# A change to a kernel

A Trainium2 kernel in raw Bass. Each change is traced through the code before it is run; then its result is given, and at the end why.

## The inputs

The reference program's inputs, by name, type and shape:

~~~text
L0_attn_x: float32 [8, 256, 128]
L0_attn_Wq: float32 [1024, 128]
L0_attn_Wk: float32 [1024, 128]
L0_attn_Wv: float32 [2048, 128]
L0_attn_Wb: float32 [16, 128]
L0_attn_Wa: float32 [16, 128]
L0_attn_A_log: float32 [16]
L0_attn_dt_bias: float32 [16]
L0_attn_Wo: float32 [128, 2048]
L0_attn_conv_q: float32 [1024, 4]
L0_attn_conv_k: float32 [1024, 4]
L0_attn_conv_v: float32 [2048, 4]
L0_ffn_weight: float32 [128, 128]
L1_attn_wq: float32 [128, 128]
L1_attn_wk: float32 [32, 128]
L1_attn_wv: float32 [32, 128]
L1_attn_wo: float32 [128, 128]
L1_ffn_Wr: float32 [8, 128]
L1_ffn_Wg: float32 [8, 512, 128]
L1_ffn_Wu: float32 [8, 512, 128]
L1_ffn_Wd: float32 [8, 128, 512]
~~~

## The kernel

This version passes the check below. Parts that the changes do not touch are left out, as marked.

~~~python
import concourse.bass as bass
from concourse import mybir
from contextlib import ExitStack
F32 = mybir.dt.float32
BF16 = mybir.dt.bfloat16
ALU = mybir.AluOpType
ACT = mybir.ActivationFunctionType
AX = mybir.AxisListType
NB, T, D = 8, 256, 128
H, DK, DV = 16, 64, 128
NE, DFF = 8, 512
NP = NB // 2
NT = 16
GH = 2
NG = H // GH
NJ = GH * 4
# ... lines 17 to 27 stand in the diff
        def sem(name):
            return ctx.enter_context(nc.semaphore(name))
        bank = [ctx.enter_context(nc.psum_tensor(f"bank{i}", [128, 512], F32)) for i in range(8)]
        X = sb("X", [128, NT, 128])
        ident = sb("ident", [128, 128])
        identb = sb("identb", [128, 128], BF16)
        emask = sb("emask", [128, 256])
        emaskb = sb("emaskb", [128, 2, 128], BF16)
        lmask = sb("lmask", [128, 2, 64])
        sel = sb("sel", [128, 30])
        wab = sb("wab", [128, 96])
        cst = sb("cst", [128, 1])
        nh = sb("nh", [128, 8])
        conv = sb("conv", [128, 32, 4])
        acst = sb("acst", [128, 5])
        WQ = sb("WQ", [128, 6144])
        wqkv = WQ[:, 0:4096]
        wo = WQ[:, 4096:6144].rearrange("p (h d) -> p h d", h=H)
        SM = sb("SM", [128, 6405])
        gB, gE = SM[96:112, 3072:3584], SM[96:112, 3584:4096]
        gx, gl, gc, gn, reset = (SM[0:80, o:o + 512] for o in (3072, 3584, 4096, 4608, 5120))
        TT = SM[:, 5888:6400].rearrange("p (t m) -> p t m", t=16)
        CS = SM[:, 5632:5888].rearrange("p (q k h) -> p q k h", q=NP, k=4)
        gate = SM[0:80, 6400:6405]
# ... lines 52 to 63 left out
        bmask = sb("bmask", [128, 64])
        idle = sb("idle", [128, 512], BF16)
        ones = sb("ones", [128, 32])
# ... lines 67 to 77 left out
        xT = sb("xnT", [128, 3, 512])
        xn = sb("xn", [128, 4, 128])
# ... lines 80 to 87 stand in the diff
        awk = W2[:, 1024:1280].rearrange("p (x c) -> p x c", x=2)
        awv, wr = W2[:, 1280:1312], W2[:, 1312:1320]
        tri = W2[:, 1320:1448].rearrange("p (t a b) -> p t a b", t=2, a=8)
# ... lines 91 to 99 stand in the diff
        QT = [SM[:, o:o + 1024].bitcast(BF16).rearrange("p (x m t) -> p x m t", x=2, m=4) for o in (2048, 3072)]
# ... lines 101 to 109 left out
        RG = [et[:, 0, :], et[:, 1, :], qb[:, 0, :], qb[:, 1, :]]
        CMP = flat(XP[:, :, :])[:, 0:256].rearrange("p (t a b) -> p t a b", t=4, a=8)
        CM2 = flat(XP[:, :, :])[:, 256:512].rearrange("p (t a b) -> p t a b", t=4, a=8)
# ... lines 113 to 122 stand in the diff
        s_nst, s_nag, s_nvar, s_nrs, s_nxn, s_ntr, s_nxT = (
            sem(f"s_n{n}") for n in ("st", "ag", "var", "rs", "xn", "tr", "xT"))
        s_kproj, s_kcopy, s_ktap, s_kconv, s_ktanh, s_kfin, s_ksq, s_ksel = (
            sem(f"s_k{n}") for n in ("proj", "copy", "tap", "conv", "tanh", "fin", "sq", "sel"))
        s_vproj, s_vcopy, s_vtap, s_vconv, s_vtanh, s_vfin, s_vtr, s_vV = (
            sem(f"s_v{n}") for n in ("proj", "copy", "tap", "conv", "tanh", "fin", "tr", "V"))
        s_gab, s_gd, s_ga, s_gn, s_gl, s_gs = (sem(f"s_g{n}") for n in ("ab", "d", "a", "n", "l", "s"))
        s_cst, s_cs, s_mk, s_gk, s_exp, s_am = (sem(f"s_{n}") for n in ("cst", "cs", "mk", "gk", "exp", "am"))
        s_bi, s_su, s_tt, s_i0, s_iy, s_ix, s_ia, s_ip, s_ib, s_ic, s_in, s_id, s_yfd, s_yfo, s_yfc = (
            sem(f"s_{n}") for n in ("bi", "su", "tt", "i0", "iy", "ix", "ia", "ip", "ib", "ic", "in", "id", "yfd", "yfo", "yfc"))
        s_bo = [sem(f"s_bo{a}") for a in range(4)]
        s_u1p, s_u1, s_v2p, s_v2, s_u2p, s_u2 = (sem(f"s_{n}") for n in ("u1p", "u1", "v2p", "v2", "u2p", "u2"))
        s_o, s_osq, s_ot, s_ms, s_mt, s_r1, s_r2, s_wo, s_x = (
            sem(f"s_{n}") for n in ("o", "osq", "ot", "ms", "mt", "r1", "r2", "wo", "x"))
        s_sgn, s_sgp, s_sgx = sem("s_sgn"), sem("s_sgp"), sem("s_sgx")
        s_one = sem("s_one")
        (s_ak, s_akv, s_akb, s_aq, s_a1, s_ay, s_a2, s_ad, s_bm, s_bx, s_tp, s_cm, s_ct, s_cq, s_de, s_dx, s_sm, s_dv, s_dc,
# ... lines 140 to 146 stand in the diff
        def squares_of(t):
# ... lines 148 to 171 left out
        NORMS = [(a, p, 4 * p, 4, xT[:, p % 3, :]) for a, p in
# ... lines 173 to 178 left out
        NI = {(a, i): k for k, (a, i, _, _, _) in enumerate(NORMS)}
# ... lines 180 to 198 left out
        STEPS += [("turn", k) for k in range(4)] + [("exp", a) for a in range(6)] + [("sum", 0), ("exp", 6), ("pv", 0)]
        STEPS += [("exp", a) for a in range(7, 12)] + [("sum", 1), ("pv", 1), ("fin", 0)]
        DSTEPS = [(0, g, 0) for g in range(4)] + [(1, g, t) for g in range(4) for t in range(2)]
# ... lines 202 to 212 stand in the diff
            q, i = (it - SH * ch) // NA, (it - SH * ch) % NA
            return (q,) + STEPS[i] if 0 <= q < NP and i < len(STEPS) else (0, "none", 0)
        USE5 = []
# ... lines 216 to 223 stand in the diff
                    USE5.append((kind, 2 * q + ch, k))
            if it in NORM_AT:
                USE5.append(NORM_AT[it])
# ... lines 227 to 230 left out
        def read5(use):
# ... lines 232 to 243 stand in the diff
        @block.sync
        def _(e):
            e.dma_start(X[:, :, :], x_d.rearrange("b (c p) d -> p (b c) d", p=128)).then_inc(l_x, 16)
            e.dma_start(ident[:, :], ident_d).then_inc(l_id, 16)
            e.dma_start(conv[:, :, :], conv_d).then_inc(l_cv, 16)
            e.dma_start(wqkv, wqkv_d).then_inc(l_wq, 16)
# ... lines 250 to 262 stand in the diff
                    e.dma_start(ahead[p, :, :, k, :], gn[32 * k + 32:32 * k + 48, :].rearrange("h (b t) -> h b t", b=2)).then_inc(s_row, 16)
                e.wait_ge(s_row, 32 * p + 32)
            def spread(n, i):
# ... lines 266 to 268 left out
                if i < 4:
                    e.dma_start(EX[:, i, :], ahead[p, h:h + 1, i // 2, :, :].rearrange("o k t -> o (k t)").to_broadcast([128, 512])).then_inc(s_ring[i // 4], 16)
                else:
                    e.dma_start(EX[:, i, :].rearrange("p (x t) -> p x t", x=4),
                                ahead[p, h:h + 1, :, :, 128:256].rearrange("o b k t -> o (b k) t").to_broadcast([128, 4, 128])).then_inc(s_ring[i // 4], 16)
# ... lines 274 to 285 left out
            def weights():
                e.wait_ge(s_gk, 3 * (NN - 2))
                for dst, src in ((flat(awq), awq_d), (flat(awk), awk_d), (awv, awv_d), (wr, wr_d), (flat(tri), tri_d), (amask, amask_d),
                                 (flat(awo), awo_d)):
                    e.dma_start(dst, src).then_inc(l_aw, 16)
# ... lines 291 to 296 stand in the diff
                    for i in range(6):
                        spread(n + 1, i)
# ... lines 299 to 313 stand in the diff
            def norm(key, b, free, value):
                i = NI[key]
                _, _, _, w, _ = NORMS[i]
                e.wait_ge(s_nxn, i + 1)
                if i != 1:
                    e.wait_ge(free, value)
                if i:
                    e.wait_ge(s_nxT, i)
                for k in range(w):
                    ins = e.transpose(b[:, k * 128:(k + 1) * 128], xn[:, k, :], ident[:, :])
                ins.then_inc(s_ntr, 1)
            def gap_wait(s):
# ... lines 326 to 328 left out
                key = gap(s, "norm")
# ... lines 330 to 568 left out
            def att(ch, it):
                q, kind, k = step(it, ch)
# ... lines 571 to 667 left out
            def router(p):
                x = xT[:, (p + 1) % 2, :]
                e.wait_ge(s_nxT, NI["ex", p] + 1)
                e.wait_ge(*free5(("router", p)))
# ... lines 672 to 724 stand in the diff
                first, n = MORE[s] if s in MORE else (0, 0)
# ... lines 726 to 791 left out
        def _(e):
            def norm(key):
                i = NI[key]
                _, _, _, w, home = NORMS[i]
                e.wait_ge(s_ntr, i + 1)
                b = bank[0] if i != 1 and i <= NI["at", 0] else bank[5]
                return e.activation(home[:, 0:w * 128], b[:, 0:w * 128], ACT.Copy).then_inc(s_nxT, 1)
# ... lines 799 to 903 left out
            for t in range(NK0):
# ... lines 905 to 915 left out
                if t == 13:
                    norm(("l0", 1))
                if t == NK0 - 2:
                    lengths1(0)
# ... lines 920 to 926 stand in the diff
            exp(0, 0)
            exp(0, 1)
            def split1(q, ch, i):
# ... lines 930 to 936 left out
                e.activation(ab[ch][f % 2].bitcast(BF16)[:, 0:512], kb[ch] if i == 0 else bankP(q, ch)[:, :], ACT.Copy).then_inc(s_a1[ch], 1)
# ... lines 938 to 941 left out
            def att(ch, it):
                q, kind, k = step(it, ch)
# ... lines 944 to 950 left out
                elif kind == "exp":
# ... lines 952 to 954 left out
                        e.wait_ge(s_dv[ch], 2 * q + 1)
# ... lines 956 to 976 stand in the diff
                    norm(NORM_AT[it])
# ... lines 978 to 1033 left out
        def _(e):
            def norm(key, part=0):
                i = NI[key]
                _, _, t0, w, _ = NORMS[i]
                if part == 2:
                    pass
                elif key[0] == "sg":
                    e.wait_ge(s_x, 8 * NG * (key[1] + 1))
                elif key[0] == "at":
                    e.wait_ge(s_sgx, key[1] + 1)
                s = st[:, i % 2, :]
                st6, mv, rs = (s[:, o:o + k * 4].rearrange("p (k w) -> p k w", k=4) for o, k in ((0, 6), (24, 2), (32, 2)))
                if part < 2:
                    for k in range(w):
                        ins = e.bn_stats(st6[:, k, :], X[:, t0 + k, :])
                    ins.then_inc(s_nst, 1)
                if part == 1:
                    return
                e.wait_ge(s_nst, i + 1)
                for k in range(w):
                    ins = e.bn_aggr(mv[:, k, :], st6[:, k, :])
                ins.then_inc(s_nag, 1)
                e.wait_ge(s_nag, i + 1)
                e.tensor_scalar(rs[:, 0:w, 0], mv[:, 0:w, 1], 1e-5, None, ALU.add).then_inc(s_nvar, 1)
            def norm2(key):
                i = NI[key]
                _, _, t0, w, _ = NORMS[i]
                s = st[:, i % 2, :]
                mv, rs = (s[:, o:o + k * 4].rearrange("p (k w) -> p k w", k=4) for o, k in ((24, 2), (32, 2)))
# ... lines 1063 to 1068 stand in the diff
            def k2(t):
# ... lines 1070 to 1072 left out
            def tap(c, y, ct, s_c, v, k):
                if k:
                    e.wait_ge(s_c, 3 * v + k)
                e.scalar_tensor_tensor(c, y[:, :, k:k + 256], conv[:, ct, k:k + 1], c, ALU.mult, ALU.add).then_inc(s_c, 1)
# ... lines 1077 to 1128 left out
            def am(n, i):
                q = 6 * n + i
                part, hh = i // 2, i % 2
# ... lines 1132 to 1212 left out
            for t in range(NK0):
# ... lines 1214 to 1218 left out
                if t == 3:
                    e.wait_ge(s_gexp, 1)
                    e.tensor_scalar(gate[:, 4:5], gate[:, 3:4], gate[:, 2:3], None, ALU.mult).then_inc(s_set, 1)
# ... lines 1222 to 1226 left out
                if t == 10:
                    e.wait_ge(s_set, NS_SET)
                    e.wait_ge(l_rs, 16)
                    for k in range(5):
                        gates2(0, k)
# ... lines 1232 to 1239 stand in the diff
                src = kb[ch] if i == 0 else bankP(q, ch)[:, :]
                e.wait_ge(s_a1[ch], f + 1)
                e.scalar_tensor_tensor(yb[ch][f % 2], ab[ch][f % 2].bitcast(BF16)[:, 0:512], acst[:, c:c + 1], src,
                                       ALU.mult, ALU.add).then_inc(s_ay[ch], 1)
# ... lines 1244 to 1267 left out
            def att(ch, it):
                q, kind, k = step(it, ch)
# ... lines 1270 to 1299 left out
                elif kind == "sum":
                    e.wait_ge(s_sm[ch], 2 * q + k + 1)
                    e.reciprocal(RC[ch], b5[:, :]).then_inc(s_b5, 1)
                elif kind == "pv":
# ... lines 1304 to 1307 left out
                    e.tensor_tensor(CT[ch][:, k, :], b[:, :], RC[ch], ALU.mult).then_inc(s_dc[ch], 1)
                elif kind == "fin":
                    e.wait_ge(s_eo[ch], q + 1)
# ... lines 1311 to 1317 stand in the diff
                e.tensor_copy(LG[:, :, :], bank[5][:, 0:32].rearrange("p (t e) -> p t e", t=4)).then_inc(s_rd, 1)
                e.wait_ge(s_rd, a + 1)
                e.tensor_reduce(S1[:, :], LG[:, :, :], AX.X, ALU.max).then_inc(s_rd, 1)
# ... lines 1321 to 1328 stand in the diff
                e.reciprocal(S1[:, :], S1[:, :]).then_inc(s_rd, 1)
                e.wait_ge(s_rd, a + 5)
                e.tensor_tensor(SC[:, :, :], SC[:, :, :], S1[:, :].unsqueeze(2).to_broadcast([128, 4, 8]), ALU.mult).then_inc(s_rd, 1)
                e.wait_ge(s_rd, a + 6)
                other = SC[:, :, :].unsqueeze(2).to_broadcast([128, 4, 8, 8])
                own = SC[:, :, :].unsqueeze(3).to_broadcast([128, 4, 8, 8])
                e.tensor_tensor(CMP, other, own, ALU.is_ge)
                e.tensor_tensor(CM2, other, own, ALU.is_gt).then_inc(s_rd, 1)
                e.wait_ge(s_rd, a + 7)
                for t in range(4):
                    e.tensor_tensor(CMP[:, t], CMP[:, t], tri[:, 0], ALU.mult)
                    ins = e.tensor_tensor(CM2[:, t], CM2[:, t], tri[:, 1], ALU.mult)
                ins.then_inc(s_rd, 1)
                e.wait_ge(s_rd, a + 8)
                e.tensor_tensor(CMP, CMP, CM2, ALU.add).then_inc(s_rd, 1)
# ... lines 1344 to 1375 stand in the diff
                    for ch in range(2):
                        e.wait_ge(*read5(("fin", 2 * p + ch, 0)))
                    norm(("ex", p))
                if it + 1 in NORM_EX:
                    norm2(NORM_EX[it + 1])
                if it + 5 in NORM_AT:
                    norm(NORM_AT[it + 5])
# ... lines 1383 to 1403 stand in the diff
                has_k, has_g, has_i, has_j, has_w = LAG < s < NN, 0 <= g < NN, 0 <= i < NN, 0 <= j < NN, w >= 0
# ... lines 1405 to 1464 left out
        def _(e):
            def norm(key):
                i = NI[key]
                _, _, _, w, _ = NORMS[i]
                rs = st[:, i % 2, 32:40].rearrange("p (k w) -> p k w", k=4)
                e.wait_ge(s_nvar, i + 1)
                if i:
                    e.wait_ge(s_nrs, i)
                e.tensor_tensor(rs[:, 0:w, 0], rs[:, 0:w, 0], nh[:, 0:w], ALU.pow).then_inc(s_nrs, 1)
# ... lines 1474 to 1480 stand in the diff
            def substitute(n):
# ... lines 1482 to 1495 left out
            def masks(n):
                em = emask[:, :].rearrange("p (k t) -> p k t", k=2)
# ... lines 1498 to 1507 left out
            for s in range(LAG, NN + LAG + 3):
# ... lines 1509 to 1519 left out
                    e.memset(SM[:, 4608:5120], 0.0).then_inc(s_one, 1)
# ... lines 1521 to 1528 stand in the diff
    from concourse import mybir as _mybir
    from concourse.bass_utils import run_bass_kernel_spmd as _run
    i = {k: np.asarray(v) for k, v in inputs.items()}
    c = np.ascontiguousarray
    f4 = np.float32
    r = np.arange(128)
    arrays = {
# ... lines 1536 to 1538 left out
        "wo": i["L0_attn_Wo"].T.reshape(16, 128, 128).transpose(1, 0, 2),
        "sgn": i["L0_ffn_weight"].T,
        "awq": i["L1_attn_wq"].T.reshape(128, 2, 2, 4, 8).transpose(0, 1, 3, 2, 4).reshape(128, 128),
# ... lines 1542 to 1550 stand in the diff
    for lv in range(6):
# ... lines 1552 to 1555 left out
    sel = (np.arange(30)[None, :] - 14 == s // 64).astype(f4)
    wab = np.zeros((128, 96), f4)
    gate = np.zeros((80, 3), f4)
# ... lines 1559 to 1562 left out
    reset = np.ones((80, 512), f4)
    reset[:, ::256] = 0
    e = np.arange(8)
    tri = np.stack([e[None, :] < e[:, None], e[None, :] > e[:, None]]).astype(f4)
    part = np.array([[0, 0, 1, 0, 2, 1], [0, 1, 0, 2, 0, 1]])
    acst = np.zeros((128, 5), f4)
# ... lines 1569 to 1573 left out
    acst[[48, 49, 50, 112, 113, 114], 4] = 1
    arrays |= {
# ... lines 1576 to 1578 left out
        "emask": np.concatenate([np.where(t <= s, f4(-1e30), f4(0)), np.where(t < s, f4(-1e30), f4(0))], axis=1),
        "lmask": lm,
        "sel": sel,
# ... lines 1582 to 1587 stand in the diff
        w = np.zeros((128, arrays[k].shape[1] // 8, 64), f4)
        w[:, :, :48] = np.tile(arrays[k].reshape(128, -1, 8), (1, 1, 6))
        arrays[k] = w.reshape(128, -1)
    w = np.zeros((4, 32, 4, 128), f4)
    w[:, :8] = i["L1_attn_wo"].T.reshape(4, 4, 8, 128).transpose(0, 2, 1, 3)
# ... lines 1593 to 1600 stand in the diff
    args = [nc.dram_tensor(k, v.shape, _mybir.dt.from_np(v.dtype), kind="ExternalInput").ap() for k, v in arrays.items()]
    out = nc.dram_tensor("out_0_dram", (NB, T, D), _mybir.dt.float32, kind="ExternalOutput").ap()
# ... lines 1603 to 1605 left out
~~~

## The check

Each version is built for the chip and then run in the instruction-level simulator with its race detector on. The run must end, and the outputs must be finite and agree with the reference within bounds. A version can fail by a data race, a semaphore race, a deadlock, NaN or inf, wrong values, a read of memory that it has not written, or a refusal by the build. The simulator fills memory that was never written with NaN and refuses most reads of bytes that still belong to an earlier tile.

## Change 1, to the kernel above

~~~diff
--- before.py
+++ after.py
@@ -17,11 +17,13 @@
 NN = NP * NG
 RK = 10
 LAG = 9
+NTL = (4 * 128 * 2 + 127 * NE) // 128
+NWT = 4
 def flat(a):
     names = "abcde"[:len(a.shape) - 1]
     return a.rearrange("p " + " ".join(names) + " -> p (" + " ".join(names) + ")")
 def program(nc, x_d, wqkv_d, conv_d, wab_d, gate_d, wo_d, sgn_d, awq_d, awk_d, awv_d, awo_d,
-            wr_d, wg_d, wu_d, wd_d, acst_d, ident_d, bmask_d, emask_d, lmask_d, sel_d, reset_d, tri_d, amask_d, out_d):
+            wr_d, wall_d, acst_d, ident_d, bmask_d, emask_d, lmask_d, sel_d, reset_d, tri_d, amask_d, disp_d, out_d):
     with ExitStack() as ctx:
         def sb(name, shape, dt=F32):
             return ctx.enter_context(nc.sbuf_tensor(name, shape, dt))
@@ -80,8 +82,9 @@
         st = sb("st", [128, 2, 40])
         RR = sb("RR", [128, 2, 4, GH])
         KQf = flat(KQ[:, :, :, :, :])
-        wg = KQf[:, 0:4096].rearrange("p (e f) -> p e f", e=NE)
-        wu = KQf[:, 4096:8192].rearrange("p (e f) -> p e f", e=NE)
+        WT = [KQf[:, 1536 * i:1536 * i + 1536] for i in range(NWT)]
+        disp = KQf[:, 6144:6421]
+        ahead_of, all_ones, kvs, pidx, kv128 = disp[:, 0:128], disp[:, 128:256], disp[:, 256:272], disp[:, 272:273], disp[:, 273:277]
         W2 = KQf[:, 8192:10240]
         sgn = sb("sgn", [128, 128])
         awq = W2[:, 0:1024].rearrange("p (x c) -> p x c", x=8)
@@ -91,9 +94,27 @@
         amask = W2[:, 1448:1512]
         amaskT = amask.bitcast(BF16)
         awo = W2[:, 1512:2024].rearrange("p (m n) -> p m n", m=4)
-        wd = WQ[:, 0:4096].rearrange("p (e f d) -> p e f d", e=NE, f=4)
+        XS = WQ[:, 0:128 * NTL].rearrange("p (k d) -> p k d", d=128)
+        XE = WQ[:, 2048:2048 + 128 * NTL]
+        YG = WQ[:, 4096:5120].rearrange("p (a t d) -> p a t d", a=2, t=4)
+        R01 = WQ[:, 5120:5184].rearrange("p (a t e) -> p a t e", a=2, t=4)
+        M01 = WQ[:, 5184:5248].rearrange("p (a t e) -> p a t e", a=2, t=4)
+        SEL = WQ[:, 5248:5280].rearrange("p (t e) -> p t e", t=4)
+        SL = WQ[:, 5280:5312].rearrange("p (t e) -> p t e", t=4)
+        TL, ST8, EN = (WQ[:, o:o + 8] for o in (5312, 5320, 5328))
+        SF = WQ[:, 5336:5344].rearrange("p (a t) -> p a t", a=2)
+        EK = WQ[:, 5344:5344 + NTL]
+        T84 = WQ[:, 5360:5392].rearrange("p (e k) -> p e k", e=8)
+        T88 = WQ[:, 5392:5456].rearrange("p (a b) -> p a b", a=8)
+        TK8 = WQ[:, 5456:5456 + 8 * NTL].rearrange("p (k e) -> p k e", e=8)
+        WAB = WQ[:, 5584:5600].rearrange("p (q a t) -> p q a t", q=2, a=2)
+        SLOT = WQ[:, 5600:5616].bitcast(mybir.dt.int32).rearrange("p (q a t) -> p q a t", q=2, a=2)
+        ROW = WQ[:, 5616:5648].bitcast(mybir.dt.int32).rearrange("p (q k) -> p q k", q=2)
+        xs = nc.dram_tensor("xs", (128 * NTL, 128), F32, kind="Internal").ap()
+        ys = nc.dram_tensor("ys", (128 * NTL, 128), F32, kind="Internal").ap()
         AMf = flat(AMt[:, :, :, :, :])
-        HB = [AMf[:, 4096 + i * 512:4608 + i * 512] for i in range(8)]
+        HB = [AMf[:, 4096 + i * 512:4608 + i * 512] for i in range(4)]
+        YS = AMf[:, 6144:6144 + 128 * NTL].rearrange("p (k d) -> p k d", d=128)
         Vf, YFf, kyf, vyf = flat(Vt[:, :, :, :, :]), flat(YF[:, :, :]), flat(ky[:, :, :, :]), flat(vy[:, :, :, :])
         PT = [[AMf[:, i * 512:(i + 1) * 512] for i in range(8)], [Vf[:, i * 512:(i + 1) * 512] for i in range(8)]]
         MXP = [SM[:, o:o + 1024].bitcast(BF16).rearrange("p (c x m n) -> p c x m n", c=2, x=2, m=4) for o in (0, 1024)]
@@ -113,10 +134,10 @@
         LG = sb("LG", [128, 4, 8])
         SC = sb("SC", [128, 4, 8])
         S1 = sb("S1", [128, 4])
-        CB = sb("CB", [128, 2, 4, 8])
-        (l_x, l_id, l_wq, l_cv, l_wab, l_gate, l_sel, l_em, l_idp, l_lm, l_rs, l_wo, l_ac, l_sgn) = (
-            sem(f"l_{n}") for n in ("x", "id", "wq", "cv", "wab", "gate", "sel", "em", "idp", "lm", "rs", "wo", "ac", "sgn"))
-        l_aw, l_gu, l_wd = sem("l_aw"), [sem(f"l_gu{i}") for i in range(8)], sem("l_wd")
+        CB = sb("CB", [128, 4, 8])
+        (l_x, l_id, l_wq, l_cv, l_wab, l_gate, l_sel, l_msk, l_rs, l_wo, l_as) = (
+            sem(f"l_{n}") for n in ("x", "id", "wq", "cv", "wab", "gate", "sel", "msk", "rs", "wo", "as"))
+        l_aw, l_dp = sem("l_aw"), sem("l_dp")
         s_row, s_ring = sem("s_row"), [sem("s_ring0"), sem("s_ring1")]
         s_out = sem("s_out")
         s_set, s_zero, s_gexp = sem("s_set"), sem("s_zero"), sem("s_gexp")
@@ -140,7 +161,9 @@
          s_eo) = ([sem(f"s_{n}0"), sem(f"s_{n}1")] for n in (
              "ak", "akv", "akb", "aq", "a1", "ay", "a2", "ad", "bm", "bx", "tp", "cm", "ct", "cq", "de", "dx", "sm", "dv", "dc", "eo"))
         s_b5 = sem("s_b5")
-        s_rp, s_rd, s_re, s_cb = (sem(f"s_{n}") for n in ("rp", "rd", "re", "cb"))
+        s_rp, s_rd, s_re, s_ps = (sem(f"s_{n}") for n in ("rp", "rd", "re", "ps"))
+        s_z, s_sc, s_xl, s_xp, s_xc, s_yc, s_yd, s_yg = (sem(f"s_{n}") for n in ("z", "sc", "xl", "xp", "xc", "yc", "yd", "yg"))
+        s_wt = [sem(f"s_wt{i}") for i in range(NWT)]
         s_g, s_u, s_rg, s_h, s_dn, s_xe = (sem(f"s_{n}") for n in ("g", "u", "rg", "h", "dn", "xe"))
         def ct_of(t):
             return (1 - t % 2) * 8 + (t // 2) % 8
@@ -202,11 +225,14 @@
         SH, NA = 8, 40
         ITEMS = {}
         for p in range(NP):
-            for k in range(36):
-                ITEMS[NA * (p + 1) + 13 + (10 * k // 9 if p < NP - 1 else k)] = (p, k)
-        NIT = max(ITEMS) + 1
+            for k in range(2 * NTL + 1):
+                ITEMS[NA * (p + 1) + 23 + k] = (p, k)
+        NORM_EX = {NA * (p + 1) + 10: ("ex", p) for p in range(NP)}
+        R1, R2, R3, R4, R5, R6 = 1, 3, 6, 7, 12, 48
+        NIT = NA * NP + 10 + R6 + 1
+        def behind(it, k):
+            return NORM_EX[it - k][1] if it - k in NORM_EX else None
         NORM_AT = {NA * q + 33: ("at", q + 1) for q in range(NP - 1)}
-        NORM_EX = {NA * (p + 1) + 10: ("ex", p) for p in range(NP)}
         MORE = {NN + LAG: (0, 8), NN + LAG + 1: (8, 10), NN + LAG + 2: (18, 8)}
         DRAIN = 26
         def step(it, ch):
@@ -216,8 +242,10 @@
         for it in range(NIT):
             if it in NORM_EX:
                 USE5.append(NORM_EX[it])
-            if it - 1 in NORM_EX:
-                USE5.append(("router", NORM_EX[it - 1][1]))
+            if behind(it, R1) is not None:
+                USE5.append(("router", behind(it, R1)))
+            if behind(it, R3) is not None:
+                USE5.append(("places", behind(it, R3)))
             for ch in range(2):
                 q, kind, k = step(it, ch)
                 if kind in ("kv", "sum", "fin"):
@@ -232,12 +260,15 @@
             if use[0] in ("at", "ex"):
                 return s_nxT, NI[use] + 1
             if use[0] == "router":
-                return s_rd, 11 * use[1] + 1
+                return s_rd, ND * use[1] + 1
+            if use[0] == "places":
+                return s_rd, ND * use[1] + 24
             return s_b5, len([u for u in USE5[:USE5.index(use) + 1] if u[0] in ("kv", "sum", "fin")])
         def free5(use):
             i = USE5.index(use)
             return read5(USE5[i - 1]) if i else (s_am, 6 * NN)
         NS_SET = 9
+        ND = 32
         NSU = 29
         NK0 = 2 * LAG + 2
         block = ctx.enter_context(nc.Block())
@@ -250,13 +281,13 @@
             e.dma_start(wab[:, :], wab_d).then_inc(l_wab, 16)
             e.dma_start(gate[:, 0:3], gate_d).then_inc(l_gate, 16)
             e.dma_start(sel[:, :], sel_d).then_inc(l_sel, 16)
-            e.dma_start(emask[:, :], emask_d).then_inc(l_em, 16)
-            e.dma_start(bmask[:, :], bmask_d).then_inc(l_idp, 16)
-            e.dma_start(lmask[:, :, :], lmask_d[:, 4:6, :]).then_inc(l_lm, 16)
+            e.dma_start(emask[:, :], emask_d).then_inc(l_msk, 16)
+            e.dma_start(bmask[:, :], bmask_d).then_inc(l_msk, 16)
+            e.dma_start(lmask[:, :, :], lmask_d[:, 4:6, :]).then_inc(l_msk, 16)
             e.dma_start(reset, reset_d).then_inc(l_rs, 16)
             e.dma_start(wo, wo_d).then_inc(l_wo, 16)
-            e.dma_start(acst[:, :], acst_d).then_inc(l_ac, 16)
-            e.dma_start(sgn[:, :], sgn_d).then_inc(l_sgn, 16)
+            e.dma_start(acst[:, :], acst_d).then_inc(l_as, 16)
+            e.dma_start(sgn[:, :], sgn_d).then_inc(l_as, 16)
             def lengths(p):
                 e.wait_ge(s_gs, p + 1)
                 for k in range(2):
@@ -291,6 +322,11 @@
             lengths(0)
             for i in range(6):
                 spread(0, i)
+            e.wait_ge(s_set, NS_SET - 1)
+            for k in range(0, NTL, 2):
+                m = min(2, NTL - k)
+                e.dma_start(xs.rearrange("(p r) d -> p r d", p=128)[:, k:k + m, :],
+                            idle[:, 0:256 * m].bitcast(F32).rearrange("p (r d) -> p r d", d=128)).then_inc(s_z, 16)
             for n in range(NN):
                 if n + 1 < NN:
                     if (n + 1) % NG == 0: lengths((n + 1) // NG)
@@ -299,15 +335,30 @@
                 blocks(n)
                 if n == NN - 3: weights()
             e.wait_ge(s_gk, 3 * NN)
-            for i in range(4):
-                e.dma_start(wg[:, 2 * i:2 * i + 2, :], wg_d[:, 2 * i:2 * i + 2, :]).then_inc(l_gu[2 * i], 16)
-                e.dma_start(wu[:, 2 * i:2 * i + 2, :], wu_d[:, 2 * i:2 * i + 2, :]).then_inc(l_gu[2 * i + 1], 16)
-            e.wait_ge(s_vproj, 2 * NN)
-            e.dma_start(wd, wd_d).then_inc(l_wd, 16)
-            for t in range(NT):
-                p, k = t // 4, t % 4
-                e.wait_ge(s_xe, 4 * (NE * p + NE - 1) + k + 1)
-                e.dma_start(out_d[t // 2, (t % 2) * 128:(t % 2) * 128 + 128, :], X[:, t, :]).then_inc(s_out, 16)
+            e.dma_start(disp, disp_d).then_inc(l_dp, 16)
+            def rows_in(p):
+                e.wait_ge(s_sc, 128 * p + 128)
+                e.wait_ge(s_xp, 4 * p)
+                for b in range(4):
+                    w = min(4, NTL - 4 * b)
+                    e.dma_start(XS[:, 4 * b:4 * b + w, :],
+                                xs[512 * b:512 * b + 128 * w, :].rearrange("(k s) d -> s k d", s=128)).then_inc(s_xl, 16)
+            def result(p, k):
+                e.wait_ge(s_yc, NTL * p + k + 1)
+                if k == 0:
+                    e.wait_ge(s_yg, 128 * p)
+                e.dma_start(ys[128 * k:128 * k + 128, :], YS[:, k, :]).then_inc(s_yd, 16)
+            def put(p):
+                for k in range(4):
+                    t = 4 * p + k
+                    e.wait_ge(s_xe, 8 * p + 4 + k + 1)
+                    e.dma_start(out_d[t // 2, (t % 2) * 128:(t % 2) * 128 + 128, :], X[:, t, :]).then_inc(s_out, 16)
+            for p in range(NP):
+                rows_in(p)
+                for k in range(NTL):
+                    result(p, k)
+                    if p and k == 3: put(p - 1)
+            put(NP - 1)
             e.wait_ge(s_out, 16 * NT)
         @block.tensor
         def _(e):
@@ -672,53 +723,90 @@
                 for k in range(4):
                     ins = e.matmul(bank[5][:, k * 8:k * 8 + 8], x[:, k * 128:(k + 1) * 128], wr, start=True, stop=True)
                 ins.then_inc(s_rp, 1)
-            def gu(p, ex, jj):
-                x = xT[:, (p + 1) % 2, :]
-                f = 32 * p + 4 * ex + jj
-                if p == 0 and jj == 0 and ex % 2 == 0:
-                    e.wait_ge(l_gu[ex], 16)
-                    e.wait_ge(l_gu[ex + 1], 16)
-                if f >= 2:
-                    e.wait_ge(s_rg, f - 1)
-                elif f == 0:
+            def places(p):
+                if p == 0:
+                    e.wait_ge(l_dp, 16)
+                e.wait_ge(s_rd, ND * p + 11)
+                e.wait_ge(*free5(("places", p)))
+                e.matmul(bank[5][:, 0:32], ahead_of, SEL[:, :, :].rearrange("p t e -> p (t e)"), start=True, stop=False, skip_group_check=True)
+                for t in range(3):
+                    e.matmul(bank[5][:, 8 * t + 8:32].rearrange("p (t e) -> p t e", e=8), all_ones,
+                             SEL[:, t:t + 1, :].to_broadcast([128, 3 - t, 8]), start=False, stop=t == 2, skip_group_check=True)
+                for t in range(4):
+                    ins = e.matmul(bank[5][:, 32:40], all_ones, SEL[:, t, :], start=t == 0, stop=t == 3, skip_group_check=True)
+                ins.then_inc(s_ps, 1)
+            def turn(p):
+                e.wait_ge(s_xl, 64 * p + 64)
+                if p:
+                    e.wait_ge(s_rg, NTL * p)
+                    e.wait_ge(s_h, NTL * p)
+                else:
                     e.wait_ge(s_vV, 2 * NN)
                     e.wait_ge(s_dc[0], 2)
                     e.wait_ge(*read5(("fin", 1, 0)))
-                e.matmul(bank[f % 2][:, :], wg[:, ex, jj * 128:(jj + 1) * 128], x, start=True, stop=True).then_inc(s_g, 1)
+                for b in range(4):
+                    for k in range(4 * b, min(4 * b + 4, NTL)):
+                        ins = e.transpose(bank[b][:, (k % 4) * 128:(k % 4) * 128 + 128], XS[:, k, :], ident[:, :])
+                    ins.then_inc(s_xp, 1)
+            def gate_mm(p, k):
+                f = NTL * p + k
+                if k == 0:
+                    e.wait_ge(s_xc, 4 * p + 4)
+                e.wait_ge(s_wt[f % NWT], 16 * (f // NWT) + 16)
+                if f >= 2:
+                    e.wait_ge(s_rg, f - 1)
+                for jj in range(4):
+                    ins = e.matmul(bank[f % 2][:, jj * 128:jj * 128 + 128], WT[f % NWT][:, jj * 128:jj * 128 + 128],
+                                   XE[:, 128 * k:128 * k + 128], start=True, stop=True)
+                ins.then_inc(s_g, 1)
+            def up_mm(p, k):
+                f = NTL * p + k
                 if f >= 2:
                     e.wait_ge(s_h, f - 1)
-                e.matmul(bank[2 + f % 2][:, :], wu[:, ex, jj * 128:(jj + 1) * 128], x, start=True, stop=True).then_inc(s_u, 1)
-            def down(p, ex, k):
-                d = 8 * p + ex
-                if k == 0:
-                    if d == 0:
-                        e.wait_ge(l_wd, 16)
-                    if d:
-                        e.wait_ge(s_xe, 4 * d)
+                for jj in range(4):
+                    ins = e.matmul(bank[2 + f % 2][:, jj * 128:jj * 128 + 128], WT[f % NWT][:, 512 + jj * 128:640 + jj * 128],
+                                   XE[:, 128 * k:128 * k + 128], start=True, stop=True)
+                ins.then_inc(s_u, 1)
+            def down_mm(p, k, part):
+                f = NTL * p + k
+                if part[0] == 0:
+                    if f:
+                        e.wait_ge(s_yc, f)
                     else:
                         e.wait_ge(s_sgx, NP)
-                    e.wait_ge(s_h, 4 * d + 4)
-                for jj in range(4):
-                    ins = e.matmul(bank[4][:, k * 128:(k + 1) * 128], HB[(4 * d + jj) % 8][:, k * 128:(k + 1) * 128],
-                                   wd[:, ex, jj, :], start=jj == 0, stop=jj == 3)
-                if k == 3:
+                    e.wait_ge(s_h, f + 1)
+                for jj in part:
+                    ins = e.matmul(bank[4][:, (f % 4) * 128:(f % 4) * 128 + 128], HB[f % 4][:, jj * 128:jj * 128 + 128],
+                                   WT[f % NWT][:, 1024 + jj * 128:1152 + jj * 128], start=jj == 0, stop=jj == 3)
+                if part[-1] == 3:
                     ins.then_inc(s_dn, 1)
+            def expert(p, n):
+                k = n // 2
+                if n == 2 * NTL:
+                    down_mm(p, NTL - 1, range(4))
+                elif n % 2 == 0:
+                    gate_mm(p, k)
+                    if k: down_mm(p, k - 1, range(2))
+                else:
+                    up_mm(p, k)
+                    if k: down_mm(p, k - 1, range(2, 4))
             def iteration(it):
                 if it in NORM_EX:
                     norm(NORM_EX[it], bank[5], *free5(NORM_EX[it]))
-                if it - 1 in NORM_EX:
-                    router(NORM_EX[it - 1][1])
+                if behind(it, R1) is not None:
+                    router(behind(it, R1))
+                if behind(it, R3) is not None:
+                    places(behind(it, R3))
+                if behind(it, R5) is not None:
+                    turn(behind(it, R5))
                 att(0, it)
                 if 0 < it < NA + 13:
                     warm()
-                p, k = ITEMS[it] if it in ITEMS else (0, 36)
-                if k < 32:
-                    gu(p, k // 4, k % 4)
+                if it in ITEMS:
+                    expert(*ITEMS[it])
                 att(1, it)
                 if DRAIN <= it < NA + 13:
                     warm()
-                if 4 <= k < 36:
-                    down(p, k // 4 - 1, k % 4)
                 if it in NORM_AT:
                     norm(NORM_AT[it], bank[5], *free5(NORM_AT[it]))
             def more(s, k):
@@ -920,7 +1008,7 @@
             ktanh(NK0 - 1)
             ksq(NK0 - 2)
             ksq(NK0 - 1)
-            e.wait_ge(l_sgn, 16)
+            e.wait_ge(l_as, 32)
             e.activation(sgn[:, :], sgn[:, :], ACT.Sign).then_inc(s_sgn, 1)
             e.wait_ge(s_zero, 3)
             sources(0)
@@ -956,21 +1044,40 @@
                     elif q:
                         e.wait_ge(s_dv[ch], 2 * q)
                     e.activation(PT[ch][f % 8], bankP(q, ch)[:, :], ACT.Exp, scale=8.0 ** -0.5).then_inc(s_dx[ch], 1)
-            def relu(p, ex, jj):
-                f = 32 * p + 4 * ex + jj
+            def relu(p, k):
+                f = NTL * p + k
                 e.wait_ge(s_g, f + 1)
                 if f >= 4:
                     e.wait_ge(s_h, f - 3)
                 e.activation(RG[f % 4], bank[f % 2][:, :], ACT.Relu).then_inc(s_rg, 1)
+            def ycopy(p, k):
+                f = NTL * p + k
+                e.wait_ge(s_dn, f + 1)
+                if p:
+                    e.wait_ge(s_yd, 16 * NTL * p)
+                e.activation(YS[:, k, :], bank[4][:, (f % 4) * 128:(f % 4) * 128 + 128], ACT.Copy).then_inc(s_yc, 1)
+            def expert(p, n):
+                k = n // 2
+                if n == 2 * NTL:
+                    ycopy(p, NTL - 1)
+                elif n % 2 == 0:
+                    relu(p, k)
+                elif k:
+                    ycopy(p, k - 1)
+            def turn(p):
+                for b in range(2):
+                    e.wait_ge(s_xp, 4 * p + b + 1)
+                    e.activation(XE[:, 512 * b:512 * b + 512], bank[b][:, :], ACT.Copy).then_inc(s_xc, 1)
             def iteration(it):
                 if it in NORM_EX:
                     norm(NORM_EX[it])
+                if behind(it, R5) is not None:
+                    turn(behind(it, R5))
                 att(0, it)
-                p, k = ITEMS[it] if it in ITEMS else (0, 36)
-                if k < 32:
-                    relu(p, k // 4, k % 4)
-                if it - 2 in NORM_EX:
-                    e.wait_ge(s_rd, 11 * NORM_EX[it - 2][1] + 3)
+                if it in ITEMS:
+                    expert(*ITEMS[it])
+                if behind(it, 2) is not None:
+                    e.wait_ge(s_rd, ND * behind(it, 2) + 3)
                     e.activation(SC[:, :, :], LG[:, :, :], ACT.Exp).then_inc(s_re, 1)
                 att(1, it)
                 if it in NORM_AT:
@@ -1063,6 +1170,10 @@
                 e.wait_ge(s_nrs, i + 1)
                 if i:
                     e.wait_ge(s_ntr, i)
+                if key[0] == "at" and key[1] >= 2:
+                    e.wait_ge(s_sc, 128 * (key[1] - 1))
+                if key == ("ex", NP - 1):
+                    e.wait_ge(s_sc, 128 * (NP - 1))
                 for k in range(w):
                     ins = e.tensor_scalar(xn[:, k, :], X[:, t0 + k, :], mv[:, k, 0:1], rs[:, k, 0:1], ALU.subtract, ALU.mult)
                 ins.then_inc(s_nxn, 1)
@@ -1232,8 +1343,7 @@
                 if t == NK0 - 3:
                     lengths1(0)
             kfin(NK0 - 1)
-            for w in (l_idp, l_lm):
-                e.wait_ge(w, 16)
+            e.wait_ge(l_msk, 48)
             def split1(q, ch, i):
                 f = 5 * q + i
                 c = 2 if i == 0 else 0
@@ -1311,7 +1421,7 @@
                     e.tensor_tensor(X[:, 2 * j:2 * j + 2, :], X[:, 2 * j:2 * j + 2, :], b5[:, 0:256].rearrange("p (t n) -> p t n", t=2),
                                     ALU.add).then_inc(s_b5, 1)
             def router(p):
-                a = 11 * p
+                a = ND * p
                 if p == 0:
                     e.wait_ge(l_aw, 112)
                 e.wait_ge(s_rp, p + 1)
@@ -1321,8 +1431,8 @@
                 e.wait_ge(s_rd, a + 2)
                 e.tensor_tensor(LG[:, :, :], LG[:, :, :], S1[:, :].unsqueeze(2).to_broadcast([128, 4, 8]), ALU.subtract).then_inc(s_rd, 1)
             def router2(p):
-                a, r = 11 * p, 10 * p
-                C = CB[:, p % 2]
+                a = ND * p
+                C = CB[:, :, :]
                 e.wait_ge(s_re, p + 1)
                 e.tensor_reduce(S1[:, :], SC[:, :, :], AX.X, ALU.add).then_inc(s_rd, 1)
                 e.wait_ge(s_rd, a + 4)
@@ -1344,32 +1454,75 @@
                 e.wait_ge(s_rd, a + 9)
                 e.tensor_reduce(C, CMP, AX.X, ALU.add).then_inc(s_rd, 1)
                 e.wait_ge(s_rd, a + 10)
-                e.scalar_tensor_tensor(C, C, 1.5, SC[:, :, :], ALU.is_lt, ALU.mult).then_inc(s_rd, 1)
+                e.tensor_scalar(R01[:, 0], C, 0.0, None, ALU.is_equal)
+                e.tensor_scalar(R01[:, 1], C, 1.0, None, ALU.is_equal)
+                e.tensor_scalar(SEL, C, 1.5, None, ALU.is_lt).then_inc(s_rd, 1)
                 e.wait_ge(s_rd, a + 11)
-                e.tensor_reduce(S1[:, :], C, AX.X, ALU.add).then_inc(s_cb, 1)
-                e.wait_ge(s_cb, 4 * p + 1)
-                e.tensor_scalar(S1[:, :], S1[:, :], 1.1920928955078125e-07, None, ALU.add).then_inc(s_cb, 1)
-                e.wait_ge(s_cb, 4 * p + 2)
-                e.reciprocal(S1[:, :], S1[:, :]).then_inc(s_cb, 1)
-                e.wait_ge(s_cb, 4 * p + 3)
-                e.tensor_tensor(C, C, S1[:, :].unsqueeze(2).to_broadcast([128, 4, 8]), ALU.mult).then_inc(s_cb, 1)
-            def hidden(p, ex, jj):
-                f = 32 * p + 4 * ex + jj
+                e.tensor_tensor(C, SEL, SC[:, :, :], ALU.mult).then_inc(s_rd, 1)
+                e.wait_ge(s_rd, a + 12)
+                e.tensor_reduce(S1[:, :], C, AX.X, ALU.add).then_inc(s_rd, 1)
+                e.wait_ge(s_rd, a + 13)
+                e.tensor_scalar(S1[:, :], S1[:, :], 1.1920928955078125e-07, None, ALU.add).then_inc(s_rd, 1)
+                e.wait_ge(s_rd, a + 14)
+                e.reciprocal(S1[:, :], S1[:, :]).then_inc(s_rd, 1)
+                e.wait_ge(s_rd, a + 15)
+                e.tensor_tensor(C, C, S1[:, :].unsqueeze(2).to_broadcast([128, 4, 8]), ALU.mult).then_inc(s_rd, 1)
+                e.wait_ge(s_rd, a + 16)
+                e.tensor_tensor(M01, R01, C.unsqueeze(1).to_broadcast([128, 2, 4, 8]), ALU.mult).then_inc(s_rd, 1)
+                e.wait_ge(s_rd, a + 17)
+                e.tensor_reduce(WAB[:, p % 2], M01, AX.X, ALU.add).then_inc(s_rd, 1)
+            def places(p):
+                a = ND * p
+                pos = bank[5][:, 0:32].rearrange("p (t e) -> p t e", t=4)
+                e.wait_ge(s_ps, p + 1)
+                e.tensor_tensor(T84, bank[5][:, 32:40].unsqueeze(2).to_broadcast([128, 8, 4]),
+                                kv128.unsqueeze(1).to_broadcast([128, 8, 4]), ALU.is_gt).then_inc(s_rd, 1)
+                e.wait_ge(s_rd, a + 19)
+                e.tensor_reduce(TL, T84, AX.X, ALU.add).then_inc(s_rd, 1)
+                e.wait_ge(s_rd, a + 20)
+                e.tensor_tensor(T88, TL.unsqueeze(1).to_broadcast([128, 8, 8]), tri[:, 0], ALU.mult).then_inc(s_rd, 1)
+                e.wait_ge(s_rd, a + 21)
+                e.tensor_reduce(ST8, T88, AX.X, ALU.add).then_inc(s_rd, 1)
+                e.wait_ge(s_rd, a + 22)
+                e.tensor_tensor(EN, ST8, TL, ALU.add).then_inc(s_rd, 1)
+                e.scalar_tensor_tensor(SL, ST8.unsqueeze(1).to_broadcast([128, 4, 8]), 128.0, pos, ALU.mult, ALU.add).then_inc(s_rd, 1)
+                e.wait_ge(s_rd, a + 24)
+                e.tensor_tensor(M01, R01, SL.unsqueeze(1).to_broadcast([128, 2, 4, 8]), ALU.mult).then_inc(s_rd, 1)
+                e.wait_ge(s_rd, a + 25)
+                e.tensor_reduce(SF, M01, AX.X, ALU.add).then_inc(s_rd, 1)
+                e.wait_ge(s_rd, a + 26)
+                e.tensor_copy(SLOT[:, p % 2], SF).then_inc(s_rd, 1)
+                e.tensor_tensor(TK8, EN.unsqueeze(1).to_broadcast([128, NTL, 8]),
+                                kvs[:, 0:NTL].unsqueeze(2).to_broadcast([128, NTL, 8]), ALU.is_le).then_inc(s_rd, 1)
+                e.wait_ge(s_rd, a + 28)
+                e.tensor_reduce(EK, TK8, AX.X, ALU.add).then_inc(s_rd, 1)
+                e.wait_ge(s_rd, a + 29)
+                e.tensor_scalar(EK, EK, NE - 1.0, 128.0, ALU.min, ALU.mult).then_inc(s_rd, 1)
+                e.wait_ge(s_rd, a + 30)
+                e.tensor_scalar(EK, EK, pidx, None, ALU.add).then_inc(s_rd, 1)
+                e.wait_ge(s_rd, a + 31)
+                e.tensor_copy(ROW[:, p % 2, 0:NTL], EK).then_inc(s_rd, 1)
+            def turn(p):
+                for b in range(2, 4):
+                    w = 128 * min(4, NTL - 4 * b)
+                    e.wait_ge(s_xp, 4 * p + b + 1)
+                    e.tensor_copy(XE[:, 512 * b:512 * b + w], bank[b][:, 0:w]).then_inc(s_xc, 1)
+            def hidden(p, k):
+                f = NTL * p + k
                 e.wait_ge(s_rg, f + 1)
                 e.wait_ge(s_u, f + 1)
-                if f >= 8:
-                    e.wait_ge(s_dn, (f - 8) // 4 + 1)
-                e.tensor_tensor(HB[f % 8], bank[2 + f % 2][:, :], RG[f % 4], ALU.mult).then_inc(s_h, 1)
-            def down(p, ex):
-                d = 8 * p + ex
-                e.wait_ge(s_dn, d + 1)
-                e.wait_ge(s_cb, 4 * p + 4)
-                for k in range(4):
-                    t = 4 * p + k
-                    if ex:
-                        e.wait_ge(s_xe, 4 * (d - 1) + k + 1)
-                    e.scalar_tensor_tensor(X[:, t, :], bank[4][:, k * 128:(k + 1) * 128], CB[:, p % 2, k, ex:ex + 1], X[:, t, :],
-                                           ALU.mult, ALU.add).then_inc(s_xe, 1)
+                if f >= 4:
+                    e.wait_ge(s_dn, f - 3)
+                e.tensor_tensor(HB[f % 4], bank[2 + f % 2][:, :], RG[f % 4], ALU.mult).then_inc(s_h, 1)
+            def total(p):
+                e.wait_ge(s_yg, 128 * p + 128)
+                for a in range(2):
+                    for k in range(4):
+                        if a:
+                            e.wait_ge(s_xe, 8 * p + k + 1)
+                        t = 4 * p + k
+                        e.scalar_tensor_tensor(X[:, t, :], YG[:, a, k, :], WAB[:, p % 2, a, k:k + 1], X[:, t, :],
+                                               ALU.mult, ALU.add).then_inc(s_xe, 1)
             def iteration(it):
                 if it + 3 in NORM_EX:
                     p = NORM_EX[it + 3][1]
@@ -1383,21 +1536,24 @@
                 if it + 2 in NORM_AT:
                     norm2(NORM_AT[it + 2])
                 att(0, it)
-                if it - 1 in NORM_EX:
-                    router(NORM_EX[it - 1][1])
-                if it - 3 in NORM_EX:
-                    router2(NORM_EX[it - 3][1])
-                p, k = ITEMS[it] if it in ITEMS else (0, 36)
-                if k < 32:
-                    hidden(p, k // 4, k % 4)
+                if behind(it, R1) is not None:
+                    router(behind(it, R1))
+                if behind(it, R2) is not None:
+                    router2(behind(it, R2))
+                if behind(it, R4) is not None:
+                    places(behind(it, R4))
+                if behind(it, R5) is not None:
+                    turn(behind(it, R5))
+                if it in ITEMS and ITEMS[it][1] % 2 and ITEMS[it][1] < 2 * NTL:
+                    hidden(ITEMS[it][0], ITEMS[it][1] // 2)
                 att(1, it)
-                if 4 <= k < 36 and k % 4 == 3:
-                    down(p, k // 4 - 1)
+                if behind(it, R6) is not None:
+                    total(behind(it, R6))
             def more(s, k):
                 first, n = MORE[s] if s in MORE else (0, 0)
                 if k < n:
                     iteration(first + k)
-            e.wait_ge(l_ac, 16)
+            e.wait_ge(l_as, 32)
             STEP_AT = {3: (0,), 4: (1,), 5: (2,), 6: (3,), 7: (4,)}
             for s in range(LAG, NN + LAG + 3):
                 g, i, j, w = s - LAG, s - LAG - 1, s - LAG - 2, s - LAG - 3
@@ -1474,7 +1630,7 @@
             e.wait_ge(s_set, 2)
             norm(("l0", 0))
             e.wait_ge(s_set, NS_SET - 1)
-            e.wait_ge(l_em, 16)
+            e.wait_ge(l_msk, 48)
             e.tensor_copy(emaskb[:, :, :], emask[:, :].rearrange("p (k t) -> p k t", k=2)).then_inc(s_zero, 1)
             e.memset(YF[:, :, :], 0.0).then_inc(s_zero, 1)
             e.memset(SU[:, :], 0.0).then_inc(s_zero, 1)
@@ -1521,8 +1677,42 @@
                 if g + 1 < NN: masks(g + 1)
                 if g < NN: substitute(g)
             e.wait_ge(s_r2, NN)
-            for key in [k[:2] for k in NORMS[NI["sg", NP - 1]:]]:
+            def scatter(p):
+                e.wait_ge(s_rd, ND * p + 27)
+                e.wait_ge(s_z, 16 * ((NTL + 1) // 2))
+                e.wait_ge(s_xl, 64 * p)
+                for t in range(4):
+                    for a in range(2):
+                        e.indirect_dma_start(out=xs, out_offset=bass.IndirectOffsetOnAxis(ap=SLOT[:, p % 2, a, t:t + 1], axis=0),
+                                             in_=xn[:, t, :], in_offset=None).then_inc(s_sc, 16)
+            def weights(p, tiles):
+                e.wait_ge(s_rd, ND * p + 32)
+                for k in tiles:
+                    f = NTL * p + k
+                    if f >= NWT:
+                        e.wait_ge(s_dn, f - NWT + 1)
+                    else:
+                        e.wait_ge(s_gk, 3 * NN)
+                    e.indirect_dma_start(out=WT[f % NWT], out_offset=None, in_=wall_d,
+                                         in_offset=bass.IndirectOffsetOnAxis(ap=ROW[:, p % 2, k:k + 1], axis=0)).then_inc(s_wt[f % NWT], 16)
+            def back(p):
+                e.wait_ge(s_yd, 16 * NTL * (p + 1))
+                if p:
+                    e.wait_ge(s_xe, 8 * p)
+                for a in range(2):
+                    for t in range(4):
+                        e.indirect_dma_start(out=YG[:, a, t, :], out_offset=None, in_=ys,
+                                             in_offset=bass.IndirectOffsetOnAxis(ap=SLOT[:, p % 2, a, t:t + 1], axis=0)).then_inc(s_yg, 16)
+            for key in (("sg", NP - 1), ("at", 1)):
                 norm(key)
+            for p in range(NP):
+                norm(("ex", p))
+                if p: back(p - 1)
+                scatter(p)
+                weights(p, range(0, 6))
+                if p + 2 < NP: norm(("at", p + 2))
+                weights(p, range(6, NTL))
+            back(NP - 1)
 def kernel(**inputs):
     import numpy as np
     import concourse.bacc as _bacc
@@ -1542,9 +1732,9 @@
         "awk": i["L1_attn_wk"].T,
         "awv": i["L1_attn_wv"].T,
         "wr": i["L1_ffn_Wr"].T,
-        "wg": i["L1_ffn_Wg"].transpose(2, 0, 1),
-        "wu": i["L1_ffn_Wu"].transpose(2, 0, 1),
-        "wd": i["L1_ffn_Wd"].transpose(2, 0, 1).reshape(4, 128, 8, 128).transpose(1, 2, 0, 3),
+        "wall": np.concatenate([i["L1_ffn_Wg"].transpose(0, 2, 1), i["L1_ffn_Wu"].transpose(0, 2, 1),
+                                i["L1_ffn_Wd"].transpose(0, 2, 1).reshape(8, 4, 128, 128).transpose(0, 2, 1, 3).reshape(8, 128, 512)],
+                               axis=2).reshape(1024, 1536),
     }
     s, t = r[:, None], r[None, :]
     lm = np.zeros((128, 6, 64), f4)
@@ -1582,6 +1772,8 @@
         "wab": wab,
         "gate": gate,
         "reset": reset,
+        "disp": np.concatenate([s < t, np.ones((128, 128)), np.broadcast_to(np.arange(16), (128, 16)), s,
+                                np.broadcast_to(128 * np.arange(4), (128, 4))], axis=1).astype(f4),
         "tri": np.broadcast_to(tri, (128, 2, 8, 8)).reshape(128, 128),
     }
     for k in ("awq", "awk"):
@@ -1593,8 +1785,8 @@
     arrays["awo"] = w.reshape(128, 512)
     bits = (np.where(s < t, f4(-1e30), f4(0)).view(np.uint32) >> 16).astype(np.uint16)
     arrays["amask"] = c(bits).view(np.float32)
-    order = ("x", "wqkv", "conv", "wab", "gate", "wo", "sgn", "awq", "awk", "awv", "awo", "wr", "wg", "wu", "wd", "acst", "ident",
-             "bmask", "emask", "lmask", "sel", "reset", "tri", "amask")
+    order = ("x", "wqkv", "conv", "wab", "gate", "wo", "sgn", "awq", "awk", "awv", "awo", "wr", "wall", "acst", "ident",
+             "bmask", "emask", "lmask", "sel", "reset", "tri", "amask", "disp")
     arrays = {k: arrays[k] for k in order}
     nc = _bacc.Bacc("TRN2", target_bir_lowering=False, num_devices=1)
     arrays = {f"in_{k}_dram": c(v) for k, v in arrays.items()}
~~~

### Trace

1. Inventory, in diff order.
- Constants: NTL = (1024+1016)//128 = 15, NWT = 4. wg/wu/wd become one `wall`; `disp` is new.
- SBUF views: WT and disp in KQ; XS, XE, YG and routing scratch in WQ; HB cut to 4; YS in AMt. DRAM: `xs`, `ys`.
- Semaphores: l_msk, l_as merged; s_cb, l_gu, l_wd removed; s_z, s_sc, s_xl, s_xp, s_xc, s_yc, s_yd, s_yg, s_wt, s_ps, l_dp added.
- Schedule: ITEMS of 31 steps, offsets R1..R6, bank 5 use "places", ND = 32.
- Sync: zero xs, rows_in, result, put. Tensor: places, turn, gate/up/down. Scalar: relu, ycopy, turn. Vector: two s_sc waits, places, turn, hidden, total. GpSimd: scatter, weights, back.
- Host: wall and disp arrays.

2. Do the views overlap? WQ: XS 0:1920, XE 2048:3968, YG 4096:5120, R01 5120:5184, M01 to 5248, SEL to 5280, SL to 5312, TL/ST8/EN to 5336, SF to 5344, EK to 5359, T84 5360:5392, T88 to 5456, TK8 to 5576, WAB 5584:5600, SLOT to 5616, ROW to 5648. disp is 128+128+16+1+4 = 277 columns, 6144:6421, after WT's 4*1536 = 6144. YS ends at 8064; the old HB reached 8192. All disjoint.

3. Old owners of these bytes. WT and disp wait for `s_gk` 3*NN, as wg did. R01 is written by Vector at it 53, after its additions of the wo products, so the wo matmuls are finished; the Trainium skill says matmuls complete in program order, so the earlier projections reading WQ are finished too. XS follows through `s_rd` and `s_sc`. The removed `s_vproj` wait is thereby covered.

4. xs zeroing. k = 0,2,..,14 gives 8 DMAs, s_z = 128; scatter waits 16*((15+1)//2) = 128. Each source is 512 bf16 = 256 fp32 for m=2. The idle memset stands in left-out lines; the wait for NS_SET-1 matches the one GpSimd already uses.

5. The s_rd count. router gives 1..3; router2 gives 4..18 (SEL is 11, WAB 18); places: T84 19, TL 20, T88 21, ST8 22, EN 23, SL 24, M01 25, SF 26, SLOT 27, TK8 28, EK 29,30,31, ROW 32. That equals ND. SLOT readers wait +27, ROW readers +32, bank 5 reuse +24: each exact. Every dependent Vector pair has a wait between them, as the Trainium skill demands for same-engine read-after-write.

6. Does the bank 5 accumulation lose bits? The first places matmul starts over 0:32, then t=0..2 add to 8:32, 16:32, 24:32. Then 32:40 starts its own group. By the Trainium skill a start clears bits of the whole bank, not data; the 0:32 group is finished by then, and 32:40 keeps its own bits for t=1..3. Sums survive.

7. Values. ahead_of[s,t] = s<t gives the strict prefix. TL = ceil(count/128), at most 4 since count ≤ 512. tri[:,0] is b<a, so ST8 is the exclusive prefix. Total tiles ≤ 15, slots < 1920. EK counts EN ≤ k, capped at 7, times 128 plus partition: a row of wall's 1024. Wall blocks hold [d,f], [d,f] and [f,jj,d], matching gate, up and down operands. T84 and SL each take one PSUM input, legal on Vector.

8. turn. PE waits s_xl 64p+64, and for p>0 s_rg and s_h 15p, so banks 0..3 are free. Scalar copies banks 0,1; Vector 512 and 384 columns from banks 2,3; gate at k=0 waits s_xc 4p+4, the full count. XE's old readers precede the transposes on PE.

9. Expert steps. n=0 gate 0, n=1 up 0 and hidden 0, n=2 gate 1 plus down 0 first half (s_h 1), n=3 second half, s_dn 1, ycopy 0. n=4 down 1 needs s_yc 1: met. Last: n=30 down 14 needs s_yc 14, given at n=29. Bank 4 is never written while ycopy reads it. HB[f%4] waits s_dn f-3; WT[f%4] reload waits s_dn f-3, and s_wt expects 16*(f//4)+16. First reload f=4 needs s_dn 1 at it 66, used at it 71.

10. Can GpSimd's order stall? After weights 0..5 (last needs s_dn 2, PE it 68) comes norm at 2, which Vector needs at it 71. Weight 14 needs s_dn 11, PE it 86; norm ex 1 is needed at it 89. back(0) needs ycopy 14 at it 93, total(0) is at it 98, scatter(1) follows Vector's it 97. For p=1, weight f=20 needs s_dn 17, it 108; norm at 3 is needed at 111. p=3 ends at it 213, total at 218, NIT = 219. No cycle. The list drops `("at", 0)`: it 0 needs that norm before all of sg 3's X exists, so it belongs before sg 3 in the left-out loop.

11. Does PE block on bank 5 between places at it 56 and Vector's read at 57? Channel 0 is then at steps 16 and 17, channel 1 at 8 and 9. sum and fin stand in the tail, beyond these. The kv position is in left-out lines; kb feeds split 0, so kv comes early.

12. xn lifetime. Scatter(p) reads xn by DMA. at 2 waits s_sc 128, at 3 256, ex 3 384; ex 1 and ex 2 follow those. The overwrite is ordered.

13. DRAM reuse. scatter(p) waits s_xl 64p; rows_in waits s_sc 128p+128; ys rewrite waits s_yg 128p; YG rewrite waits s_xe 8p; ycopy waits s_yd 240p. All are full counts, so the Trainium skill's warning about partial DMA counts on a shared semaphore is respected. The eight scatters in flight together write distinct rows, since slots are unique.

14. Merged loads: l_msk is waited at 48, l_as at 32, full totals.

15. Weighing: no fault found. The riskiest access is the scatter from xn and into xs, closed by the s_sc waits in norm2 and by unique SLOT values. Residual doubt lies in how unordered scatters are judged and in the unseen bank 5 steps. The forecast is a pass.

Verdict before the run: it passes the check (chance of passing: 75 in 100).

### Result

The version passed the check. It also gave the right result on a Trainium2 chip.

## Why change 1 passed

A near version failed with a data race:

~~~text
PsumBankConflict: PSUM bank conflict (core 0): PE WRITE(bank4) and the earlier Activation READ(bank4) both use PSUM bank 4, partitions 0-31, and nothing orders them: the earlier instruction is Activation instruction #1208 and engine PE is only synchronized with Activation instructions through #1207.
Prior Instruction I-12632 : ACT Activation wait:S[s_dn]>=1 out=[dt.float32@AM_set+6144:[[9216, 128], [1, 128]]] in=[dt.float32@bank4_set:[[512, 128], [1, 128]], 0, 1, 0] func=ActivationFunctionType.Copy  update:S[s_yc]++1
[cut]
~~~

From that version to this one:

~~~diff
--- before.py
+++ after.py
@@ -771,6 +771,6 @@
                 f = NTL * p + k
                 if part[0] == 0:
-                    if f >= 4:
-                        e.wait_ge(s_yc, f - 3)
+                    if f:
+                        e.wait_ge(s_yc, f)
                     else:
                         e.wait_ge(s_sgx, NP)
@@ -1708,9 +1708,10 @@
             for p in range(NP):
                 norm(("ex", p))
+                if p: back(p - 1)
                 scatter(p)
                 weights(p, range(0, 6))
                 if p + 2 < NP: norm(("at", p + 2))
                 weights(p, range(6, NTL))
-                back(p)
+            back(NP - 1)
 def kernel(**inputs):
     import numpy as np
~~~

The tightest place is bank 4, shared by PE's down products and Scalar's `ycopy`. `down_mm` rotates four 128-column quarters by `f % 4`, but all four lie in one PSUM bank. Distinct columns do not separate the engines: the Trainium skill says a TensorE write against a ScalarE read in one bank and quadrant collides even at disjoint columns.

The line that keeps it right is `if f: e.wait_ge(s_yc, f)`. For f = 1 PE waits for `s_yc` 1, the end of `ycopy` 0; for f = 14 it waits for 14. The copy of f itself waits for `s_dn` f+1, so writes and reads alternate. The second half has no wait of its own, but it follows the first half on PE, and the copy needs the increment after it.

The near version waited `s_yc` f-3 and only from f = 4, which protects a column quarter, not the bank. Its message names the Activation read waiting `s_dn` >= 1 and writing offset 6144, which is `ycopy` 0 into YS tile 0. The PE writer is not named; it is likely down f = 1, which there had only `s_sgx` and `s_h` waits. The rule comes from the skill page and the message alike. The second hunk, which moves `back(p)` behind the next `norm(("ex", p))`, touches no access to bank 4 and has no part in this message. By step 10's numbers the old order would have stalled as well: `back(0)` waits for ycopy 14 at it 93, while Vector needs norm ex 1 at it 89. No run shown tests that. The given result adds a correct run on the chip.

The trace in hindsight. The forecast was right. Step 9 decided it: down 1 needs `s_yc` 1, down 14 needs `s_yc` 14, and so "Bank 4 is never written while ycopy reads it". That is the fault that the near version's message reports, though step 15 ranked the scatter as the riskiest access. 

Several steps leaned on left-out lines, among them 3 for the earlier projections and wo products, 4 for the `idle` memset, 8 for XE's old readers, 10 for where `("at", 0)` is normed, 11 for the place of kv and of the tail steps in `STEPS`. In 10, "The list drops" is loose: the left-out lines did not change and both versions pass, so the old list cannot have held `("at", 0)` either; the step's conclusion, that it is normed in the left-out loop, stands. The pass settles step 15's doubts for this run: the scatters were accepted, and the bank 5 steps did not stall.

To carry over. When a change rotates one engine's outputs through column slices of a single PSUM bank while another engine copies them out, check that the writer waits for the latest copy from that bank, not only for the copy that frees its own slice.
